# A change to a kernel

A Trainium2 kernel in raw Bass. Each change is traced through the code before it is run; then its result is given, and at the end why.

## The inputs

From the reference program:

~~~python
kernel_name = 'mk_recurrent_d1_jaxref_r2_0768df'
_drawn_inputs = setup_inputs
def setup_inputs(seed: int=0):
    np.random.seed(seed)
    _w = jnp.asarray
    def _L0_attn_setup():
        import jax, jax.numpy as jnp
        import numpy as np
        B, T, D, R = (8, 1024, 1024, 4)
        key = jax.random.key(seed)
        ks = jax.random.split(key, 9)
        u = jax.random.normal(ks[0], (B, T, D), dtype=jnp.float32)
        a = 3.0 + 0.2 * jax.random.uniform(ks[1], (D,), dtype=jnp.float32)
        b = 0.02 * jax.random.normal(ks[2], (D,), dtype=jnp.float32)
        c = 0.02 * jax.random.normal(ks[3], (D,), dtype=jnp.float32)
        d = 0.02 * jax.random.normal(ks[4], (D,), dtype=jnp.float32)
        gate_w = jax.random.normal(ks[5], (D, D), dtype=jnp.float32) / np.float32(np.sqrt(D))
        gate_b = jnp.zeros((D,), dtype=jnp.float32)
        d_lr_u = 0.02 * jax.random.normal(ks[6], (D, R), dtype=jnp.float32)
        d_lr_v = 0.02 * jax.random.normal(ks[7], (R, D), dtype=jnp.float32)
        return {'u': u, 'a': a, 'b': b, 'c': c, 'd': d, 'gate_w': gate_w, 'gate_b': gate_b, 'd_lr_u': d_lr_u, 'd_lr_v': d_lr_v}
    _L0_attn_in = _L0_attn_setup()
    def _L0_ffn_setup():
        import jax, jax.numpy as jnp
        import numpy as np
        TOP_K = 2
        key = jax.random.key(seed)
        ks = jax.random.split(key, 5)
        B, S, D, INTER, E = (4, 1024, 1024, 1024, 8)
        x = jax.random.normal(ks[0], (B, S, D), dtype=jnp.float32)
        w1 = jax.random.normal(ks[1], (INTER, D), dtype=jnp.float32) * (1.0 / np.sqrt(D))
        w3 = jax.random.normal(ks[2], (INTER, INTER), dtype=jnp.float32) * (1.0 / np.sqrt(INTER))
        w2 = jax.random.normal(ks[3], (D, INTER), dtype=jnp.float32) * (1.0 / np.sqrt(INTER))
        wr = jax.random.normal(ks[4], (E, D), dtype=jnp.float32) * (1.0 / np.sqrt(D))
        return {'x': x, 'w1': w1, 'w3': w3, 'w2': w2, 'wr': wr}
    _L0_ffn_in = _L0_ffn_setup()
    _d = {'L0_attn_u': _L0_attn_in['u'], 'L0_attn_a': _L0_attn_in['a'], 'L0_attn_b': _L0_attn_in['b'], 'L0_attn_c': _L0_attn_in['c'], 'L0_attn_d': _L0_attn_in['d'], 'L0_attn_gate_w': _L0_attn_in['gate_w'], 'L0_attn_gate_b': _L0_attn_in['gate_b'], 'L0_attn_d_lr_u': _L0_attn_in['d_lr_u'], 'L0_attn_d_lr_v': _L0_attn_in['d_lr_v'], 'L0_ffn_w1': _L0_ffn_in['w1'], 'L0_ffn_w3': _L0_ffn_in['w3'], 'L0_ffn_w2': _L0_ffn_in['w2'], 'L0_ffn_wr': _L0_ffn_in['wr']}
    _x0 = _d['L0_attn_u']
    _d['L0_attn_u'] = jax.random.normal(jax.random.fold_in(jax.random.key(seed), 1), (4, 1024, 1024), dtype=_x0.dtype)
    del _x0
    return _d
def setup_inputs(seed=0):
    import zlib
    import numpy as np
    out = dict(_drawn_inputs(seed))
    spreads = {'L0_attn_gate_b': (0.0, 0.8)}
    factors = {'L0_attn_a': 8.0,
     'L0_attn_b': 8.0,
     'L0_attn_c': 8.0,
     'L0_attn_gate_w': 4.385,
     'L0_attn_d_lr_u': 8.0,
     'L0_attn_d_lr_v': 8.0,
     'L0_ffn_w1': 7.842,
     'L0_ffn_w3': 2.955,
     'L0_ffn_wr': 8.0}
    for name, (base, spread) in spreads.items():
        noise = np.random.default_rng([zlib.crc32(name.encode()), seed]).standard_normal(out[name].shape)
        drawn = base * np.exp(spread * noise) if base else spread * noise
        out[name] = jnp.asarray(drawn.astype(out[name].dtype))
    for name, factor in factors.items():
        out[name] = (out[name] * factor).astype(out[name].dtype)
    return out
~~~

## The kernel

This version passes the check below. Parts that the changes do not touch are left out, as marked.

~~~python
from contextlib import ExitStack
import concourse.bass as bass
from concourse import mybir
P = 128
D = 1024
KT = D // P
TOK = 4096
SEQ = 1024
UT = 1024
HT = 512
E = 8
RANK = 4
EPS = 1e-5
Q = 32
NQ = P // Q
QC = D // NQ
NU = 4
GATE = 4
L2 = 5
NN = L2 + NU
BATCH = (1, 2, 0, 3)
RAW = 2
SOURCE = {L2: 2, L2 + 1: 3, L2 + 2: 0, L2 + 3: 1}
FOLDED = tuple(n for n in SOURCE if SOURCE[n] < RAW)
JOBS = [(u, r) for u in (2, 3, 0, 1) for r in range(KT)] + [("wr", 0)]
JOBS += [("w1", r) for r in range(KT)]
PLACES = 9
BANKS = 5
# ... lines 29 to 31 left out
ALU = mybir.AluOpType
ACT = mybir.ActivationFunctionType
AX = mybir.AxisListType
CA, CB, CC, CD, CG, CU, CV, CW, CN = 0, 8, 16, 24, 32, 40, 72, 104, 360
CHAINS = ((0, 1), (2,), (3, 4), (5, 6))
CHAINS0 = ((0, 1), (3,), (2,), (4,), (5, 6))
OUT_OF = {1: (0, 0), 4: (1, 0), 5: (1, 1), 6: (0, 1)}
AT_OF = {v: k for k, v in OUT_OF.items()}
BLK = {"a": (0, 0), "c": (1, 0), "b": (0, 1), "d": (1, 1)}
LO_PLACE = ("l0", "l1", "f", "b", "c", "a", "d")
X_FROM = ("a", "c", "f", "b", "c", "a", "d")
PLACE = (
# ... lines 44 to 54 left out
         p=(5, 35), h2=(4, 35), h3=(1, 36), h4=(7, 36), h5=(4, 37), h6=(0, 37)),
    dict(a=(1, 38), c=(6, 38), h0=(7, 39), l0=(8, 39), b=(4, 40), d=(3, 40), h1=(0, 41), l1=(2, 41), f=(5, ("p", 5)),
         p=(7, 42), h2=(8, 42), h3=(0, 43), h4=(2, 43), h5=(8, 44), h6=(5, 44)),
    dict(a=(0, 45), c=(4, 45), h0=(2, 46), l0=(6, 46), b=(8, 47), d=(1, 47), h1=(5, 48), l1=(3, 48), f=(7, ("p", 6)),
         p=(2, 49), h2=(6, 49), h3=(5, 50), h4=(3, 50), h5=(6, 51), h6=(7, 51)),
    dict(a=(5, 52), c=(8, 52), h0=(3, 53), l0=(4, 53), b=(6, 54), d=(0, 54), h1=(7, 55), l1=(1, 55), f=(2, ("p", 7)),
         p=(3, 56), h2=(4, 56), h3=(7, 57), h4=(1, 57), h5=(4, 58), h6=(2, 58)),
)
TAIL, TAIL_AFTER = 7, 59
ROW_OF = tuple(Q * q + (0 if q % 2 else Q - E) for q in range(NQ))
class Waits:
    def __init__(self, eng):
        self.eng = eng
        self.seen = {}
    def wait_ge(self, sem, value):
        if value > self.seen.get(id(sem), 0):
            self.seen[id(sem)] = value
            self.eng.wait_ge(sem, value)
def counts(*names):
    return {name: k + 1 for k, name in enumerate(names)}
def lo_place(n, i):
    if 1 < n < GATE and i in (2, 5):
        return x_from(n, i)
    return f"l{i}" if n == 0 and i in (2, 3) else LO_PLACE[i]
def x_from(n, i):
    if 1 < n < GATE and i in (2, 5):
        return {2: "a", 5: "f"}[i]
    return "f" if (n, i) == (0, 3) else X_FROM[i]
def chains(n):
    return CHAINS if n else CHAINS0
def order(n):
    return [i for c in chains(n) for i in c]
def rank(n, i):
    return 7 * n + order(n).index(i)
def layer_of(n):
    return 0 if n < GATE else 1 if n == GATE else 2
TILES = [(n, p, j) for n in range(NN) for p in range(7) for j in range(4)]
def tile_of(t):
    n, p, j = TILES[t]
    return n, order(n)[p], j
HI = counts(*((0, i) for i in (2, 4, 5, 6)), *((n, i) for n in range(1, NN) for i in range(7)))
LO = HI
TS = counts(*((0, k) for k in (2, 4, 1)), *((n, k) for n in range(1, NN) for k in (1, 2, 4, 3)))
SS = counts(*((0, k) for k in (1, 2, 4)), *((w, k) for w in (1, 2) for k in (1, 3, 2, 4)))
WH = counts(*((0, p) for p in (4, 2, 5, 6)), *((1, p) for p in range(5)), (2, 0), (1, 5), (2, 1), (1, 6),
            *((2, p) for p in range(2, 7)))
WO = counts(*((0, p) for p in (2, 4, 5, 6)), *((w, p) for w in (1, 2) for p in range(7)))
LN = counts(*((n, b) for n in range(RAW, GATE) for b in "acbd"))
LQ = counts(*((n, b) for n in range(GATE) for b in "acbd"))
FOLD = counts(*((n, b) for n in FOLDED for b in "acbd"))
PH = counts(*((n, i) for n in range(L2, NN - 1) for i in (1, 4, 5, 6)), *((NN - 1, i) for i in (4, 5, 1, 6)))
GX = counts(*((i, j) for i in OUT_OF for j in range(4)))
MV = counts(*(2 * u + h for u in (2, 3, 0, 1) for h in range(2)))
BACK = (counts(*range(RAW, GATE)), counts(*range(RAW, GATE), *((n, h) for n in FOLDED for h in range(2))))
PIECES = {"a": 4, "c": 2}
PART = counts(*((b, k) for b in "ac" for k in range(PIECES[b])))
HALVES = (slice(0, 2), slice(2, 4))
def program(nc, x, xT, xa, wB, w11, w1, wr, w2T, small, out):
# ... lines 113 to 130 left out
    xh_d = nc.dram_tensor("xh_d", (2, 2, P, 4, HT), F32).ap()
    H_d = nc.dram_tensor("H_d", (NU, 2, 2, P, 4, HT), F32).ap()
    sw_d = nc.dram_tensor("sw_d", (E, 1), F32).ap()
    mv_d = nc.dram_tensor("mv_d", (2 * NU, 2, HT), F32).ap()
    with ExitStack() as ctx:
        def sb(name, shape, dt=F32):
            return ctx.enter_context(nc.sbuf_tensor(name, shape, dt))
        def ps(name, shape):
            return ctx.enter_context(nc.psum_tensor(name, shape, F32))
        def sem(name):
            return ctx.enter_context(nc.semaphore(name))
        def both(name):
            with nc.sbuf_tensor(name + "f", [P, 4, HT], F32) as f:
                pass
            return f, sb(name + "r", [P, 4, HT], F32R)
        with nc.sbuf_tensor("w2f", [P, KT, D], F32) as w2f:
            pass
        W = [(both(f"wh{p}"), both(f"wl{p}")) for p in range(7)]
        X = []
        for q in range(PLACES):
            if q == TAIL:
                with nc.sbuf_tensor("tail", [P, 4, HT], F32) as tail:
                    pass
            X.append(both(f"x{q}"))
        s1 = sb("s1", [P, 4, HT])
        u3 = sb("u3", [P, 4, HT])
        rows = sb("rows", [P, 2, D])
        bcs = [sb(f"bc{h}", [P, 2, HT]) for h in range(2)]
        cst = sb("cst", [P, CN])
        L = sb("L", [P, TOK // P, E])
        lg = sb("lg", [P, KT * Q])
        mhalf = sb("mhalf", [P, 4])
        iota = sb("iota", [P, E])
        mvu = sb("mvu", [P, 2 * NU, Q])
        nm = sb("nm", [P, 1])
        acs = sb("acs", [P, 2 * NU, 2, 4])
        ws = sb("ws", [P, KT])
        wrs = sb("wrs", [P, 1])
        sw = sb("sw", [P, E])
        hb = sb("hb", [P, KT])
        aa = sb("aa", [P, KT])
# ... lines 172 to 179 left out
        def w_f(p, part):
            return W[p][part][0][:, :, :]
        def w_r(p, part):
            return W[p][part][1][:, :, :]
        def w_from(w, p):
            return {0: w_f(2, 1), 1: w_f(6, 1), 2: w_f(6, 0)}.get(p, w_f(p, 1)) if w == 0 else w_f(p, 1)
        def piece(buf, c0, m, n):
            return buf[:, c0:c0 + m * n].rearrange("p (m n) -> p m n", n=n)
# ... lines 188 to 192 left out
        rest = piece(routes, 512, TOK // P, E)
        top = piece(routes, 768, 2, TOK // P)
        g12 = piece(routes, 832, 2, TOK // P)
        dl, th = routes[:, 896:928], routes[:, 928:960]
        tag = routes[:, 960:992]
        Gt, Gi, pr = piece(st0, 128, KT, E), piece(st0, 192, KT, E), piece(st0, 256, KT, RANK)
        xt = rows[:, :, :].rearrange("p a n -> p (a n)").rearrange("p (t n) -> p t n", n=HT)
        wr32 = cst[:, CW:CW + KT * Q].rearrange("p (k e) -> p k e", e=Q)
        tb = tail[:, :, :].rearrange("p a n -> p (a n)")
        o32 = [tb[:, c + Q:c + 5 * Q] for c in (0, 5 * Q)]
        y8, x8, fin = tb[:, 512:768], tb[:, 768:1024], tb[:, 1024:1280]
        gate8 = u3[:, 0, 0:QC]
        yt = lg[:, 0:KT * Q].rearrange("p (k e) -> p k e", e=Q)
        main = [ps(f"main{i}", [P, HT]) for i in range(BANKS)]
        lgp = [ps(f"lgp{i}", [P, HT]) for i in range(2)]
        spare = ps("spare", [P, HT])
        acc = [lgp[1], spare]
        s_row = [sem(f"s_row{i}") for i in range(2)]
        s_pl = [sem(f"s_pl{i}") for i in range(PLACES)]
        s_wl = [sem(f"s_wl{i}") for i in range(7)]
        s_cst = sem("s_cst")
        s_po = sem("s_po")
        s_pz = sem("s_pz")
        s_xs = [sem(f"s_xs{b}") for b in "acbd"]
        s_ln = sem("s_ln")
        s_dv = sem("s_dv")
        s_hi = sem("s_hi")
        s_lo = sem("s_lo")
        s_t = sem("s_t")
        s_x0 = {b: [sem(f"s_x0{b}{k}") for k in range(PIECES[b])] for b in "ac"}
        s_w0 = {b: [sem(f"s_w0{b}{k}") for k in range(PIECES[b])] for b in "ac"}
        s_xh0 = sem("s_xh0")
# ... lines 225 to 229 left out
        s_td = sem("s_td")
        s_hq = sem("s_hq")
# ... lines 232 to 253 left out
        s_lq = sem("s_lq")
        s_rt = sem("s_rt")
# ... lines 256 to 272 left out
        s_x8 = sem("s_x8")
        s_oz = sem("s_oz")
        s_ft = sem("s_ft")
        s_fm = sem("s_fm")
        s_fe = sem("s_fe")
        s_fin = sem("s_fin")
        s_cp = sem("s_cp")
        s_out = sem("s_out")
        rows8 = [slice(Q * q, Q * q + E) for q in range(NQ)]
        last8 = [slice(r, r + E) for r in ROW_OF]
        def job_buf(q):
            return rows[:, q % 2, :]
        def job_loaded(on, q):
            on.wait_ge(s_row[q % 2], 16 * (q // 2 + 1))
        def job_done(on, q):
            on.wait_ge(s_st2, q + 1)
        def part(v, b, k):
            m = 4 // PIECES[b]
            return v[:, k * m:(k + 1) * m, :]
        def xf(n, name):
            return X[PLACE[n][name][0]][0][:, :, :]
        def xr(n, name):
            return X[PLACE[n][name][0]][1][:, :, :]
        def in_group(v, q):
            return v.rearrange("p (j q i) -> p q j i", q=NQ, i=Q)[:, q, :, :]
        def done(g):
            return 4 * (g + 1)
        def vacated(on, n, name):
# ... lines 301 to 307 left out
            elif was == "T1":
                on.wait_ge(s_t, TS[(0, 1)])
                on.wait_ge(s_lq, LQ[(0, "b")])
            elif isinstance(was, tuple):
                for j in range(4):
# ... lines 313 to 315 left out
        def raw_in(on, n, b):
            if n == 0 and b in "ac":
                for s in s_x0[b]:
                    on.wait_ge(s, 16)
            elif RAW <= n < GATE:
                on.wait_ge(s_ln, LN[(n, b)])
            elif n in FOLDED:
                on.wait_ge(s_fs, FOLD[(n, b)])
            else:
                loaded_in(on, n, b)
        def loaded_in(on, n, b):
            q, v = loads[(n, b)]
            on.wait_ge(s_pl[q], v)
        def x_in(on, n, i):
            on.wait_ge(s_lo, LO[(n, i)])
        def w_in(on, w, i):
            if w == 0 and i < 2:
                b = "ac"[i]
                on.wait_ge(s_wo0, PART[(b, PIECES[b] - 1)])
            elif w == 0 and i == 3:
                on.wait_ge(s_wz, 2)
            else:
                on.wait_ge(s_wo, WO[(w, i)])
        def part_in(on, b, k):
            on.wait_ge(s_xo0, PART[(b, k)])
            on.wait_ge(s_wo0, PART[(b, k)])
        def mm(n, i, j):
            return 4 * rank(n, i) + j + 1
        def pv(n, i, j):
            return 20 * n + 4 * (i - 2) + j + 1
        def pa(n, i, j):
            return 8 * n + 4 * i + j + 1
        def sl(n, i, j):
            return 12 * (n - RAW) + 4 * (i - 4) + j + 1
        def c_buf(n, i, j):
            if i == 1 and n >= L2:
                return xf(n, "p")[:, j, :]
            if i in (1, 5):
                return u3[:, j, :]
            if i == 6:
                return s1[:, j, :]
            return xf(n, "o")[:, j, :] if n < L2 else xt[:, j, :]
        def c_ready(on, n, i, j):
            if i == 1:
                on.wait_ge(s_pa, pa(n, i, j))
            elif n < RAW:
                on.wait_ge(s_pv, pv(n, i, j))
            else:
                on.wait_ge(s_sl, sl(n, i, j))
        def c_gone(on, n, i, j):
            if n < GATE:
                if i in (1, 5):
                    on.wait_ge(s_su[j], 32 * n + (16 if i == 1 else 32))
                elif i == 6:
                    on.wait_ge(s_ss[j], 16 * n + 16)
                else:
                    on.wait_ge(s_sg[j], 16 * n + 16)
            elif n == GATE:
                on.wait_ge(s_gx, GX[(i, j)])
            else:
                on.wait_ge(s_ph, PH[(n, i)])
        def bank_free(on, n, i, j):
            was = before_in_bank[(n, i, j)]
            if was is None:
                return
            if was[1] < 2:
                on.wait_ge(s_pa, pa(*was))
            elif was[:2] == (0, 3):
                on.wait_ge(s_p3, was[2] + 1)
            else:
                on.wait_ge(s_pv, pv(*was))
# ... lines 387 to 397 left out
        FB = [b for b in range(BANKS) if b not in ending][0]
        made8 = [main[FB][:, 0:P], lgp[0][:, 0:P]]
# ... lines 400 to 404 left out
        def _(eng):
            on = Waits(eng)
            def row(q):
                if q >= 2:
                    job_done(on, q - 2)
                of, r = JOBS[q]
                if of == "wr":
                    src = wr
                elif of == "w1":
                    src = w1[r * P:(r + 1) * P, :]
                else:
                    r0 = BATCH[of] * SEQ + r * P
                    src = x[r0:r0 + P, :]
                eng.dma_start(job_buf(q)[0:E, :] if of == "wr" else job_buf(q), src).then_inc(s_row[q % 2], 16)
            def sums_out():
                job_done(on, JOBS.index(("wr", 0)))
                eng.dma_start(sw_d, wrs[0:E, :]).then_inc(s_sws, 16)
            def sums_back():
                on.wait_ge(s_sws, 16)
                eng.dma_start(sw[:, :], sw_d.rearrange("e o -> (o e)").partition_broadcast(P)).then_inc(s_swl, 16)
            def first_block(b, k):
                src = xa[k] if b == "a" else part(xT[BATCH[0], 1, 0], b, k)
                eng.dma_start(part(xf(0, b), b, k), src).then_inc(s_x0[b][k], 16)
            def first_weights(b, k):
                src = w11[k] if b == "a" else part(wB[0, 0, 1], b, k)
                eng.dma_start(part(w_from(0, "ac".index(b)), b, k), src).then_inc(s_w0[b][k], 16)
            def weights(w, p, o, k):
                if w:
                    on.wait_ge(s_mm, done(7 * ((GATE, L2)[w - 1] - 1) + p))
                eng.dma_start(w_f(p, 1), wB[w, o - 1, k - 1]).then_inc(s_wl[p], 16)
# ... lines 435 to 448 left out
            def save(b):
                raw_in(on, RAW, b)
                kh, h = BLK[b]
                eng.dma_start(xh_d[kh, h], xf(RAW, b)).then_inc(s_xs["acbd".index(b)], 16)
            def stats_out(s):
                on.wait_ge(s_mvs, MV[s])
                to = mv_d[s].rearrange("r (t q i) -> q (r t) i", q=NQ, i=Q)
                for q in range(NQ):
                    eng.dma_start(to[q], mvs[Q * q:Q * q + 8, :]).then_inc(s_mvd, 16)
# ... lines 458 to 470 left out
            def gated(i, j):
                k = GX[(i, j)] - 1
                if k < 4:
                    job_done(on, len(JOBS) - 1)
                else:
                    on.wait_ge(s_gx, k - 3)
                o, h = OUT_OF[i]
                eng.dma_start(xt[:, k % 4, :], xh_d[o, h, :, j, :]).then_inc(s_xt[k % 4], 16)
            def copy(s):
                r0, r1 = max(E, s * P), (s + 1) * P
                eng.dma_start(out[r0:r1, :], x[r0:r1, :]).then_inc(s_cp, 16)
# ... lines 482 to 487 left out
            load(0, "d")
            eng.dma_start(cst[:, :], small).then_inc(s_cst, 16)
            weights(0, 4, 2, 2)
            row(0)
            row(1)
            for t in range(4, len(TILES)):
# ... lines 494 to 550 left out
                    sums_out()
                if n == GATE - 1 and at == (3, 0):
                    sums_back()
                if (n, p, j) in save_at:
                    save(save_at[(n, p, j)])
                if n == NN - 1:
                    if at == (3, 0):
                        on.wait_ge(s_oz, 1)
                        for q in range(NQ):
                            eng.dma_start(x8[last8[q], :], x[0:E, q * QC:(q + 1) * QC]).then_inc(s_x8, 16)
                    if at == (3, 1):
                        on.wait_ge(s_mm, done(7 * (NN - 1) + 1))
                        for r in range(2):
                            eng.dma_start(w2f[:, 4 * r:4 * r + 4, :],
                                          w2T.rearrange("(k p) n -> p k n", p=P)[:, 4 * r:4 * r + 4, :]).then_inc(s_w2, 16)
                    if at == (3, 2):
                        on.wait_ge(s_oz, 1)
                        on.wait_ge(s_yt, 1)
                        for q in range(NQ):
                            for g in range(NQ):
                                eng.dma_start(y8[last8[q], :].rearrange("e (k c) -> e k c", c=P)[:, :, Q * g:Q * (g + 1)],
                                              yt[rows8[g], 2 * q:2 * q + 2, :]).then_inc(s_ye, 16)
            on.wait_ge(s_fin, 2)
            eng.dma_start(out[0:E, 0:2 * QC].rearrange("e (q c) -> q e c", c=QC),
                          fin[ROW_OF[0]:ROW_OF[0] + 2 * E, :]).then_inc(s_out, 16)
            on.wait_ge(s_cp, 16 * (TOK // P))
            on.wait_ge(s_out, 16 * 2)
        @block.gpsimd
        def _(eng):
            on = Waits(eng)
            eng.memset(mhalf[:, :], -0.5).then_inc(s_po, 1)
            eng.iota(iota[:, :], pattern=[[-1, E]], base=E, channel_multiplier=0,
                     allow_small_or_imprecise_dtypes=True).then_inc(s_po, 1)
            eng.memset(mvu[:, :, 8:Q], 0.0).then_inc(s_po, 1)
            count = [3]
            def link(ins):
                count[0] += 1
                ins.then_inc(s_po, 1)
                on.wait_ge(s_po, count[0])
            def deviations(s):
                job_done(on, 4 * MV[s] - 1)
                eng.tensor_scalar(mvu[:, s, 0:4], acs[:, s, 0, :], 1.0 / D, None, ALU.mult)
                link(eng.tensor_scalar(mvu[:, s, 4:8], acs[:, s, 1, :], 1.0 / D, EPS, ALU.mult, ALU.add))
                eng.tensor_tensor(mvu[:, s, 4:8], mvu[:, s, 4:8], mhalf[:, :], ALU.pow).then_inc(s_mv, 1)
            for s in MV:
                deviations(s)
            on.wait_ge(s_ln, LN[(GATE - 1, "d")])
            eng.memset(Pz, 0.0).then_inc(s_pz, 1)
            eng.memset(y[:, :, E:Q], 0.0).then_inc(s_y, 1)
            on.wait_ge(s_mm, done(TAIL_AFTER))
            eng.memset(tb[:, 0:D + QC], 0.0).then_inc(s_oz, 1)
        @block.scalar
        def _(eng):
            on = Waits(eng)
            count = [0]
            def link(ins):
                count[0] += 1
                ins.then_inc(s_ac, 1)
                on.wait_ge(s_ac, count[0])
            on.wait_ge(s_po, 1)
            eng.activation(nm[:, :], mhalf[:, 0:1], ACT.Silu)
            def row_sums(q):
# ... lines 613 to 625 left out
            def first_block(b, k):
                on.wait_ge(s_x0[b][k], 16)
                eng.activation(part(xr(0, "h" + "01"[b == "c"]), b, k), part(xf(0, b), b, k), ACT.Copy).then_inc(s_xh0, 1)
            def first_weights(b, k):
                p = "ac".index(b)
                on.wait_ge(s_w0[b][k], 16)
                if (b, k) == ("a", 0):
                    eng.activation(w_r(0, 0)[:, 0, 0:2 * P], w_from(0, 0)[:, 0, 0:2 * P], ACT.Copy).then_inc(s_wc, 1)
                    eng.activation(w_r(0, 0)[:, 0, 2 * P:HT], w_from(0, 0)[:, 0, 2 * P:HT], ACT.Copy).then_inc(s_wh0, 1)
                    return
                eng.activation(part(w_r(p, 0), b, k), part(w_from(0, p), b, k), ACT.Copy).then_inc(s_wh0, 1)
            def high3(e):
                vacated(on, 0, "h3")
                on.wait_ge(s_td, e + 1)
                of = HALVES[e]
                eng.activation(xr(0, "h3")[:, of, :], xf(0, "f")[:, of, :], ACT.Copy).then_inc(s_hq, 1)
            def weights3(e):
                on.wait_ge(s_sd, e + 1)
                of = HALVES[e]
                eng.activation(w_r(3, 0)[:, of, :], w_f(3, 1)[:, of, :], ACT.Copy).then_inc(s_wq, 1)
            def activated(n, b):
                on.wait_ge(s_fd, FOLD[(n, b)])
                eng.activation(xf(n, b), xf(n, b), ACT.Silu, scale=-1.0).then_inc(s_fs, 1)
            def high(n, i):
                vacated(on, n, f"h{i}")
                if i in (0, 1, 6):
                    raw_in(on, n, x_from(n, i))
                else:
                    on.wait_ge(s_t, TS[(n, {2: 2, 3: 3, 4: 4, 5: 1}[i])])
                eng.activation(xr(n, f"h{i}"), xf(n, x_from(n, i)), ACT.Copy).then_inc(s_hi, 1)
            def weights(w, p):
                if p in (0, 1, 4):
                    on.wait_ge(s_wl[p], wloads[(w, p)])
                else:
                    on.wait_ge(s_s, SS[(w, {5: 1, 2: 2, 3: 3, 6: 4}[p])])
                if (w, p) == (0, 6):
                    on.wait_ge(s_wo, WO[(0, 2)])
                eng.activation(w_r(p, 0), w_from(w, p), ACT.Copy).then_inc(s_wh, 1)
            def evict(n, i, j):
                bk = main[bank[(n, i, j)]][:, :]
                if i == 0:
                    on.wait_ge(s_mm, mm(n, i, j))
                    if n:
                        c_gone(on, n - 1, 6, j)
                    eng.activation(s1[:, j, :], bk, ACT.Copy).then_inc(s_pa, 1)
                elif (n, i) == (0, 3):
                    on.wait_ge(s_mm, mm(n, i, j))
                    c_gone(on, 0, 1, j)
                    eng.activation(u3[:, j, :], bk, ACT.Copy).then_inc(s_p3, 1)
                elif i == 1:
                    on.wait_ge(s_mm, mm(n, i, j))
                    if n >= L2:
                        vacated(on, n, "p")
                    elif n:
                        c_gone(on, n - 1, 5, j)
                    if n == GATE:
                        on.wait_ge(s_hb, 1)
                        eng.activation(c_buf(n, i, j), bk, ACT.Tanh, bias=hb[:, j:j + 1], scale=0.5).then_inc(s_pa, 1)
                    elif n < RAW:
                        eng.activation(c_buf(n, i, j), bk, ACT.Copy).then_inc(s_pa, 1)
                    else:
                        eng.activation(c_buf(n, i, j), bk, ACT.Silu).then_inc(s_pa, 1)
                elif i in OUT_OF and n >= RAW:
                    on.wait_ge(s_pv, pv(n, i, j))
                    c, o = c_buf(n, i, j), OUT_OF[i][0]
                    if n == GATE:
                        on.wait_ge(s_hb, 1)
                        eng.activation(c, c, ACT.Tanh, bias=hb[:, 4 * o + j:4 * o + j + 1], scale=0.5).then_inc(s_sl, 1)
                    else:
                        eng.activation(c, c, ACT.Silu).then_inc(s_sl, 1)
            def store(n, i, j):
                if n < GATE and i in OUT_OF:
                    c_ready(on, n, i, j)
                    o, h = OUT_OF[i]
                    eng.dma_start(H_d[n, o, h, :, j, :], c_buf(n, i, j)).then_inc(
                        s_ss[j] if i == 6 else s_sg[j] if i == 4 else s_su[j], 16)
# ... lines 702 to 715 left out
            for t in range(4, len(TILES)):
# ... lines 717 to 752 left out
                if at == (0, 0) and n == GATE:
                    on.wait_ge(s_cst, 16)
                    eng.activation(hb[:, :], cst[:, CG:CG + KT], ACT.Copy, scale=0.5).then_inc(s_hb, 1)
                    eng.activation(aa[:, :], cst[:, CA:CA + KT], ACT.Tanh).then_inc(s_hb, 1)
                if at == (1, 0) and n == GATE:
                    on.wait_ge(s_dl, 1)
# ... lines 759 to 792 left out
                    if at == (4, 0):
                        weights(n - 3, 6)
                if (n, p, j) in job_at:
                    row_sums(job_at[(n, p, j)])
            evict(NN - 1, 6, 3)
            for e in range(2):
                on.wait_ge(s_fm, e + 1)
                eng.activation(gate8[:, e * P:(e + 1) * P], made8[e], ACT.Silu).then_inc(s_fe, 1)
            on.wait_ge(s_fin, 2)
            eng.dma_start(out[0:E, 2 * QC:4 * QC].rearrange("e (q c) -> q e c", c=QC),
                          fin[ROW_OF[2]:ROW_OF[2] + 2 * E, :]).then_inc(s_out, 16)
        @block.tensor
        def _(eng):
            on = Waits(eng)
            def three(o, sh, sl_, mh, ml, first, last):
                eng.matmul(o, sh, mh, start=first, stop=False, skip_group_check=True)
                eng.matmul(o, sh, ml, start=False, stop=False, skip_group_check=True)
                return eng.matmul(o, sl_, mh, start=False, stop=last, skip_group_check=True)
            def warm(idle, times):
                on.wait_ge(s_one, 1)
                for q in range(times):
                    eng.matmul(idle[:, q % 4 * P:(q % 4 + 1) * P], ones, ones, start=True, stop=True)
            def first_product(k):
# ... lines 816 to 833 left out
                for j in range(4):
                    ins = eng.matmul(out_of[j], wl[:, k, js[j]], xh[:, k, :], start=False, stop=False, skip_group_check=True)
                    if k == 3:
                        ins.then_inc(s_mm, 1)
            def second_product(k):
                xh, xl = xr(0, "h1"), xr(0, "l1")
                wh, wl = w_r(1, 0), w_r(1, 1)
                part_in(on, "c", k * PIECES["c"] // 4)
                for j in range(4):
                    bank_free(on, 0, 1, j)
                    js = slice(j * P, (j + 1) * P)
                    ins = three(main[bank[(0, 1, j)]][:, :], wh[:, k, js], wl[:, k, js], xh[:, k, :], xl[:, k, :],
                                False, k == 3)
                    if k == 3:
                        ins.then_inc(s_mm, 1)
            def product(n, i, j):
                w = layer_of(n)
# ... lines 851 to 859 left out
                for k in range(4):
# ... lines 861 to 866 left out
                    else:
                        ins = three(o, xh[:, k, js], xl[:, k, js], wh[:, k, :], wl[:, k, :], first, last)
                ins.then_inc(s_mm, 1)
            def logits(n, b):
                kh, h = BLK[b]
                on.wait_ge(s_cst, 16)
                raw_in(on, n, b)
                if n and kh == 0:
                    on.wait_ge(s_rt, 2 * n + h - 1)
                for k in range(4):
                    for q in range(NQ):
                        ins = eng.matmul(lgp[h][Q * q:Q * (q + 1), 0:P].rearrange("p (j i) -> p j i", i=Q),
                                         wr32[:, 4 * kh + k, :], in_group(xf(n, b)[:, k, :], q),
                                         start=(kh == 0 and k == 0), stop=(kh == 1 and k == 3))
                ins.then_inc(s_lq, 1)
            def aggregate(n, i, of):
                o, h = OUT_OF[i]
                on.wait_ge(s_pz, 2)
                on.wait_ge(s_rt, 2 * NU)
                u = SOURCE[n]
                for j in of:
                    c_ready(on, n, i, j)
                    for q in range(NQ):
                        ins = eng.matmul(acc[o][Q * q:Q * (q + 1), 0:P].rearrange("p (k i) -> p k i", i=Q),
                                         Pz[:, 8 * u + 4 * h + j, :], in_group(c_buf(n, i, j), q),
                                         start=(n == L2 and h == 0 and j == 0), stop=(n == NN - 1 and h == 1 and j == 3))
                return ins
            def last_product(o, e):
                on.wait_ge(s_w2, 32)
                on.wait_ge(s_ft, 2 - o)
                on.wait_ge(s_pv, pv(*fb_user[FB]))
                on.wait_ge(s_yt, 1)
                for k in range(4 * o, 4 * o + 4):
                    for q in range(NQ):
                        c, r = Q * (k + 1 + k // 4) - (ROW_OF[q] - Q * q), q * QC + P * e
                        ins = eng.matmul(made8[e][Q * q:Q * (q + 1), :], tb[:, c:c + Q], w2f[:, k, r:r + P],
                                         start=(k == 4), stop=(k == 3))
                return ins
            warm(spare, 8)
            for k in range(4):
                first_product(k)
            for k in range(4):
                second_product(k)
            for t in range(7, len(TILES)):
                n, p, j = TILES[t]
                at = (p, j)
                if (n, p) != (0, 1):
                    product(*tile_of(t))
                if n == 0:
                    if at == (1, 3):
                        for b in "acbd":
                            logits(0, b)
                if n in (1, 2, 3) and at == (0, 3):
                    for b in "acbd":
                        logits(n, b)
                if n == L2 and at == (3, 2):
                    on.wait_ge(s_um, 1)
                    on.wait_ge(s_one, 1)
                    on.wait_ge(s_rt, 2 * NU)
                    eng.matmul(lgp[0][:, 0:RANK], ones, prs[:, :], start=True, stop=True).then_inc(s_at, 1)
                if n > L2 and at == (0, 1):
                    for i in (1, 4, 5, 6):
                        aggregate(n - 1, i, range(4)).then_inc(s_ph, 1)
            for i in (4, 5, 1, 6):
                aggregate(NN - 1, i, range(4)).then_inc(s_ph, 1)
# ... lines 932 to 936 left out
        def _(eng):
            on = Waits(eng)
            count = [0]
            def link(ins):
                count[0] += 1
                ins.then_inc(s_dv, 1)
                on.wait_ge(s_dv, count[0])
            def tt(o, a, b, op):
                return eng.tensor_tensor(o, a, b, op)
            def stats_turned(s):
                on.wait_ge(s_mv, MV[s])
                on.wait_ge(s_po, 3)
                if MV[s] > 1:
                    on.wait_ge(s_mvd, 16 * NQ * (MV[s] - 1))
                eng.transpose(mvs[:, :], mvu[:, s, :]).then_inc(s_mvs, 1)
            def first_block(b, k):
                if (b, k) == ("a", 0):
                    on.wait_ge(s_xd, 1)
                else:
                    on.wait_ge(s_xh0, PART[(b, k)] - 1)
                h = "01"[b == "c"]
                tt(part(xr(0, "l" + h), b, k), part(xf(0, b), b, k), part(xr(0, "h" + h), b, k).bitcast(F32),
                   ALU.subtract).then_inc(s_xo0, 1)
            def first_weights(b, k):
                on.wait_ge(s_wh0, PART[(b, k)])
                if (b, k) == ("a", 0):
                    on.wait_ge(s_wc, 1)
                p = "ac".index(b)
                tt(part(w_r(p, 1), b, k), part(w_from(0, p), b, k), part(w_r(p, 0), b, k).bitcast(F32),
                   ALU.subtract).then_inc(s_wo0, 1)
            def difference(e):
                for b in "bd":
                    raw_in(on, 0, b)
                of = HALVES[e]
                tt(xf(0, "f")[:, of, :], xf(0, "d")[:, of, :], xf(0, "b")[:, of, :], ALU.subtract).then_inc(s_td, 1)
            def low3(e):
                on.wait_ge(s_hq, e + 1)
                vacated(on, 0, "l3")
                of = HALVES[e]
                tt(xr(0, "l3")[:, of, :], xf(0, "f")[:, of, :], xr(0, "h3")[:, of, :].bitcast(F32),
                   ALU.subtract).then_inc(s_lz, 1)
            def weights_difference(e):
                for s in s_w0["a"]:
                    on.wait_ge(s, 16)
                on.wait_ge(s_wl[5], wloads[(0, 5)])
                of = HALVES[e]
                tt(w_f(3, 1)[:, of, :], w_f(2, 1)[:, of, :], w_f(5, 1)[:, of, :], ALU.subtract).then_inc(s_sd, 1)
            def low_weights3(e):
                on.wait_ge(s_wq, e + 1)
                of = HALVES[e]
                tt(w_r(3, 1)[:, of, :], w_f(3, 1)[:, of, :], w_r(3, 0)[:, of, :].bitcast(F32), ALU.subtract).then_inc(s_wz, 1)
            def normalize(n, b):
                h = BLK[b][1]
                loaded_in(on, n, b)
                on.wait_ge(s_bc[h], 16 * BACK[h][n])
                mean, rstd = (bcs[h][:, r, :].unsqueeze(1).to_broadcast([P, 4, HT]) for r in range(2))
                link(tt(xf(n, b), xf(n, b), mean, ALU.subtract))
                tt(xf(n, b), xf(n, b), rstd, ALU.mult).then_inc(s_ln, 1)
            def fold(n, b):
                kh, h = BLK[b]
                v = xf(n, b)
                loaded_in(on, n, b)
                on.wait_ge(s_bc[1], 16 * BACK[1][(n, h)])
                job_done(on, len(JOBS) - 1)
                mean, rstd = bcs[1][:, 0, :], bcs[1][:, 1, :].unsqueeze(1).to_broadcast([P, 4, HT])
                for j in range(4):
                    o = 4 * kh + j
                    ins = eng.scalar_tensor_tensor(v[:, j, :], mean, ws[:, o:o + 1], v[:, j, :], ALU.mult, ALU.subtract)
                link(ins)
                tt(v, v, rstd, ALU.mult).then_inc(s_fd, 1)
# ... lines 1007 to 1079 left out
            def w_sum(w, k):
                def lo_of(p):
                    return w_f(p, 1)
                if k == 1:
                    if w == 0:
                        on.wait_ge(s_sd, 2)
                        on.wait_ge(s_wl[4], wloads[(0, 4)])
                        tt(lo_of(5), lo_of(5), lo_of(4), ALU.add).then_inc(s_s, 1)
                    else:
                        for p in (3, 4):
                            on.wait_ge(s_wl[p], wloads[(w, p)])
                        on.wait_ge(s_mm, done(7 * ((GATE, L2)[w - 1] - 1) + 5))
                        tt(lo_of(5), lo_of(3), lo_of(4), ALU.add).then_inc(s_s, 1)
                elif k == 3:
                    on.wait_ge(s_wl[2], wloads[(w, 2)])
                    on.wait_ge(s_s, SS[(w, 1)])
                    tt(lo_of(3), lo_of(2), lo_of(3), ALU.subtract).then_inc(s_s, 1)
                elif k == 2:
                    on.wait_ge(s_s, SS[(w, 1)])
                    if w:
                        on.wait_ge(s_s, SS[(w, 3)])
                    tt(w_from(w, 2), lo_of(5), lo_of(2), ALU.subtract).then_inc(s_s, 1)
                else:
                    on.wait_ge(s_s, SS[(w, 2)])
                    if w == 0:
                        on.wait_ge(s_wo0, PART[("c", 1)])
                    else:
                        on.wait_ge(s_wl[6], wloads[(w, 6)])
                    tt(lo_of(6), lo_of(6), w_from(w, 2), ALU.subtract).then_inc(s_s, 1)
            def low_weights(w, p):
                on.wait_ge(s_wh, WH[(w, p)])
                if p == 2:
                    on.wait_ge(s_s, SS[(w, 4 if w else 2)])
                elif p == 5:
                    on.wait_ge(s_s, SS[(w, 2)])
                elif p == 4:
                    on.wait_ge(s_s, SS[(w, 1)])
                tt(w_r(p, 1), w_from(w, p), w_r(p, 0).bitcast(F32), ALU.subtract).then_inc(s_wo, 1)
            def evict(n, i, j):
                if i < 2 or (n, i) == (0, 3):
                    return
                bk = main[bank[(n, i, j)]][:, :]
                on.wait_ge(s_mm, mm(n, i, j))
                old = s1[:, j, :]
                dst = old
                if i == 2:
                    on.wait_ge(s_pa, pa(n, 0, j))
                elif i == 3:
                    on.wait_ge(s_pv, pv(n, 2, j))
                    if n < L2:
                        c_gone(on, n, 1, j)
                    else:
                        c_gone(on, n - 1, 5, j)
                    dst = u3[:, j, :]
                elif i == 4:
                    if n < L2:
                        vacated(on, n, "o")
                    elif n == L2:
                        on.wait_ge(s_gx, 16)
                    else:
                        c_gone(on, n - 1, 4, j)
                    dst = c_buf(n, 4, j)
                    if n == 0:
                        on.wait_ge(s_pv, pv(0, 3, j))
                        old = u3[:, j, :]
                elif i == 5:
                    old = u3[:, j, :]
                    dst = old
                    on.wait_ge(s_pv, pv(n, 3, j))
                tt(dst, old, bk, ALU.add).then_inc(s_pv, 1)
            def upper(j):
                on.wait_ge(s_p3, j + 1)
                on.wait_ge(s_pv, pv(0, 2, j))
                tt(u3[:, j, :], u3[:, j, :], s1[:, j, :], ALU.add).then_inc(s_pv, 1)
            def gated(i, j):
                k = GX[(i, j)] - 1
# ... lines 1156 to 1163 left out
                if h == 0 and j == 3:
                    link(ins)
                    ins = eng.tensor_scalar(ug8[:, 4 * o:4 * o + 4, :], first8, 0.5, None, ALU.mult)
                ins.then_inc(s_gx, 1)
            def logits_turned(c):
                on.wait_ge(s_lq, 2 * (c + 1))
                on.wait_ge(s_rt, c)
                flat = lg[:, 0:P]
                link(eng.transpose(flat, lgp[c % 2][:, 0:P]))
                eng.tensor_copy(L[:, 4 * c:4 * c + 4, :], flat.rearrange("p (j e) -> p j e", e=Q)[:, :, 0:E]).then_inc(s_rt, 1)
            def logits_normalized():
                on.wait_ge(s_rt, 2 * NU)
                on.wait_ge(s_swl, 16)
                on.wait_ge(s_mv, len(MV))
                for s in range(2 * RAW):
                    of = L[:, 4 * s:4 * s + 4, :]
                    mean, rstd = (mvu[:, s, 4 * e:4 * e + 4].unsqueeze(2).to_broadcast([P, 4, E]) for e in range(2))
                    part_ = piece(lg[:, 0:P], 32 * s, 4, E)
                    link(tt(part_, mean, sw[:, :].unsqueeze(1).to_broadcast([P, 4, E]), ALU.mult))
                    link(tt(of, of, part_, ALU.subtract))
                    link(tt(of, of, rstd, ALU.mult))
            def each(v):
                return v.unsqueeze(2).to_broadcast([P, TOK // P, E])
            def two_greatest():
                on.wait_ge(s_rt, 2 * NU)
                on.wait_ge(s_ln, LN[(GATE - 1, "d")])
                number = iota[:, :].unsqueeze(1).to_broadcast([P, TOK // P, E])
                of = L[:, :, :]
                for r in range(2):
# ... lines 1193 to 1197 left out
                    if r == 0:
                        link(eng.scalar_tensor_tensor(rest, chosen[0], -3.0e38, of, ALU.mult, ALU.add))
                        of = rest
                tt(dl, top[:, 0, :], top[:, 1, :], ALU.subtract).then_inc(s_dl, 1)
            def shares():
                on.wait_ge(s_th, 1)
                on.wait_ge(s_pz, 1)
                eng.tensor_scalar(g12[:, 0, :], th, 0.5, 0.5, ALU.mult, ALU.add)
                link(eng.tensor_scalar(g12[:, 1, :], th, -0.5, 0.5, ALU.mult, ALU.add))
                tt(chosen[0], chosen[0], each(g12[:, 0, :]), ALU.mult)
                link(tt(chosen[1], chosen[1], each(g12[:, 1, :]), ALU.mult))
                tt(Pz[:, :, 0:E], chosen[0], chosen[1], ALU.add).then_inc(s_pz, 1)
            def mean_of_gated():
                on.wait_ge(s_cst, 16)
                on.wait_ge(s_gx, 16)
                link(tt(um[:, :], us[:, 0, :], us[:, 1, :], ALU.add))
                link(eng.tensor_scalar(um[:, :], um[:, :], 0.5 / SEQ, None, ALU.mult))
                du = cst[:, CU:CU + KT * RANK].rearrange("p (k r) -> p k r", r=RANK)
                link(tt(pr[:, :, :], du, um[:, :].unsqueeze(2).to_broadcast([P, KT, RANK]), ALU.mult))
                eng.tensor_reduce(prs[:, :], pr[:, :, :].rearrange("p k r -> p r k"), AX.X, ALU.add).then_inc(s_um, 1)
            def attention():
                on.wait_ge(s_at, 1)
                link(eng.tensor_copy(rr[:, :], lgp[0][:, 0:RANK]))
                dv = cst[:, CV:CV + KT * RANK].rearrange("p (k r) -> p k r", r=RANK)
                link(tt(pr[:, :, :], dv, rr[:, :].unsqueeze(1).to_broadcast([P, KT, RANK]), ALU.mult))
                link(eng.tensor_reduce(de[:, :], pr[:, :, :], AX.X, ALU.add))
                link(eng.scalar_tensor_tensor(de[:, :], de[:, :], 1.0 / max(1.0, float(RANK)), cst[:, CD:CD + KT],
                                              ALU.mult, ALU.add))
                on.wait_ge(s_hb, 2)
                link(eng.tensor_copy(Gt[:, :, 0], aa[:, :]))
                for t in range(1, E):
                    link(tt(Gt[:, :, t], Gt[:, :, t - 1], aa[:, :], ALU.mult))
                link(eng.tensor_copy(Gi[:, :, :], Gt[:, :, :]))
                link(eng.tensor_scalar(Gi[:, :, 0], Gt[:, :, 0], 1e-6, None, ALU.max))
                link(eng.reciprocal(Gi[:, :, :], Gi[:, :, :]))
                def col(c0):
                    return cst[:, c0:c0 + KT].unsqueeze(2).to_broadcast([P, KT, E])
                y8s = y[:, :, 0:E]
                link(tt(y8s, ug8[:, :, :], col(CB), ALU.mult))
                link(tt(y8s, y8s, Gi[:, :, :], ALU.mult))
                for t in range(1, E):
                    link(tt(y[:, :, t], y[:, :, t], y[:, :, t - 1], ALU.add))
                link(tt(y8s, y8s, Gt[:, :, :], ALU.mult))
                link(tt(y8s, y8s, col(CC), ALU.mult))
                link(tt(ug8[:, :, :], ug8[:, :, :], de[:, :].unsqueeze(2).to_broadcast([P, KT, E]), ALU.mult))
                link(tt(y8s, y8s, ug8[:, :, :], ALU.add))
                on.wait_ge(s_y, 1)
                eng.transpose(yt[:, :, :].rearrange("p k e -> p (k e)"), y[:, :, :].rearrange("p k e -> p (k e)")).then_inc(s_yt, 1)
            def aggregate_turned(o):
                on.wait_ge(s_ph, PH[(NN - 1, 5 if o else 6)])
                on.wait_ge(s_oz, 1)
                eng.transpose(o32[o], acc[o][:, 0:P]).then_inc(s_ft, 1)
            eng.memset(ones, 1.0).then_inc(s_one, 1)
            on.wait_ge(s_x0["a"][0], 16)
            eng.tensor_copy(part(xr(0, "h0"), "a", 0), part(xf(0, "a"), "a", 0)).then_inc(s_xd, 1)
            for k in range(PIECES["a"]):
                first_block("a", k)
# ... lines 1255 to 1267 left out
            for t in range(4, len(TILES)):
# ... lines 1269 to 1386 left out
                    stats_turned(turned_at[(n, p, j)])
                if n == GATE:
                    if at == (0, 1):
                        two_greatest()
                    if at == (2, 1):
                        shares()
                if n == L2:
                    if at == (1, 2):
                        mean_of_gated()
                    if at == (5, 2):
                        attention()
            evict(NN - 1, 6, 3)
            aggregate_turned(1)
            aggregate_turned(0)
            on.wait_ge(s_x8, 16 * NQ)
            on.wait_ge(s_ye, 16 * NQ * NQ)
            for e in range(2):
                of = slice(e * P, (e + 1) * P)
                on.wait_ge(s_fe, e + 1)
                link(tt(fin[:, of], gate8[:, of], y8[:, of], ALU.mult))
                tt(fin[:, of], fin[:, of], x8[:, of], ALU.add).then_inc(s_fin, 1)
def kernel(**inputs):
    import numpy as np
# ... lines 1410 to 1413 left out
    def rows(v):
        return np.ascontiguousarray(v.reshape(KT, P, -1).transpose(1, 0, 2).reshape(P, -1))
    def blocks(w):
        return w.reshape(2, HT, 2, 4, P).transpose(0, 2, 4, 3, 1)
# ... lines 1418 to 1431 left out
    args = [nc.dram_tensor(n, a.shape, mybir.dt.from_np(a.dtype), kind="ExternalInput").ap() for n, a in arrays.items()]
    out = nc.dram_tensor("out", (TOK, D), F32, kind="ExternalOutput").ap()
# ... lines 1434 to 1437 left out
~~~

## The check

Each version is built for the chip and then run in the instruction-level simulator with its race detector on. The run must end, and the outputs must be finite and agree with the reference within bounds. A version can fail by a data race, a semaphore race, a deadlock, NaN or inf, wrong values, a read of memory that it has not written, or a refusal by the build. The simulator fills memory that was never written with NaN and refuses most reads of bytes that still belong to an earlier tile. The race detector takes semaphore waits and drains, with what follows from them, as order. Queue order serves between TensorE's matmuls and transposes, except in the row-tile case below; on another engine it does not order a compute instruction's write after an earlier compute instruction's read, whatever the distance. It also counts as data races, when nothing orders them, two engines on one PSUM bank and 32-partition quadrant, reads included; two matmuls from different row tiles of one tiling mode into one bank and quadrant; and two Pool instructions in which different Q7 cores both read or both write the same 16 partitions, the cores being counted from each operand's start partition. A wait on an engine's compute instruction covers its earlier compute instructions. Most reads of SBUF or PSUM bytes last written under another tensor's name are refused, padding included.

## Change 1, to the kernel above

~~~diff
--- before.py
+++ after.py
@@ -159,6 +159,7 @@
         cst = sb("cst", [P, CN])
         L = sb("L", [P, TOK // P, E])
         lg = sb("lg", [P, KT * Q])
+        wr2 = sb("wr2", [P, KT, Q], F32R)
         mhalf = sb("mhalf", [P, 4])
         iota = sb("iota", [P, E])
         mvu = sb("mvu", [P, 2 * NU, Q])
@@ -212,6 +213,7 @@
         s_wl = [sem(f"s_wl{i}") for i in range(7)]
         s_cst = sem("s_cst")
         s_po = sem("s_po")
+        s_wr2 = sem("s_wr2")
         s_pz = sem("s_pz")
         s_xs = [sem(f"s_xs{b}") for b in "acbd"]
         s_ln = sem("s_ln")
@@ -582,7 +584,11 @@
             eng.iota(iota[:, :], pattern=[[-1, E]], base=E, channel_multiplier=0,
                      allow_small_or_imprecise_dtypes=True).then_inc(s_po, 1)
             eng.memset(mvu[:, :, 8:Q], 0.0).then_inc(s_po, 1)
-            count = [3]
+            on.wait_ge(s_cst, 16)
+            eng.tensor_copy(wr2[:, :, :], wr32).then_inc(s_po, 1)
+            on.wait_ge(s_po, 4)
+            eng.tensor_tensor(wr2[:, :, E:2 * E], wr32[:, :, 0:E], wr2[:, :, 0:E].bitcast(F32), ALU.subtract).then_inc(s_wr2, 1)
+            count = [4]
             def link(ins):
                 count[0] += 1
                 ins.then_inc(s_po, 1)
@@ -873,6 +879,19 @@
                 raw_in(on, n, b)
                 if n and kh == 0:
                     on.wait_ge(s_rt, 2 * n + h - 1)
+                if h == 0:
+                    on.wait_ge(s_wr2, 1)
+                    if n:
+                        x_in(on, n, kh)
+                    for k in range(4):
+                        for part_ in ("h", "l"):
+                            of = xr(n, f"{part_}{kh}")
+                            for q in range(NQ):
+                                ins = eng.matmul(lgp[h][0:Q, 0:P].rearrange("p (j i) -> p j i", i=Q), wr2[:, 4 * kh + k, :], in_group(of[:, k, :], q),
+                                                 start=(kh == 0 and k == 0 and part_ == "h"),
+                                                 stop=(kh == 1 and k == 3 and part_ == "l"))
+                    ins.then_inc(s_lq, 1)
+                    return
                 for k in range(4):
                     for q in range(NQ):
                         ins = eng.matmul(lgp[h][Q * q:Q * (q + 1), 0:P].rearrange("p (j i) -> p j i", i=Q),
@@ -1170,7 +1189,11 @@
                 on.wait_ge(s_rt, c)
                 flat = lg[:, 0:P]
                 link(eng.transpose(flat, lgp[c % 2][:, 0:P]))
-                eng.tensor_copy(L[:, 4 * c:4 * c + 4, :], flat.rearrange("p (j e) -> p j e", e=Q)[:, :, 0:E]).then_inc(s_rt, 1)
+                flat = flat.rearrange("p (j e) -> p j e", e=Q)
+                if c % 2:
+                    eng.tensor_copy(L[:, 4 * c:4 * c + 4, :], flat[:, :, 0:E]).then_inc(s_rt, 1)
+                else:
+                    tt(L[:, 4 * c:4 * c + 4, :], flat[:, :, 0:E], flat[:, :, E:2 * E], ALU.add).then_inc(s_rt, 1)
             def logits_normalized():
                 on.wait_ge(s_rt, 2 * NU)
                 on.wait_ge(s_swl, 16)
~~~

### Trace

1. Hunks in order.
 - SBUF `wr2`, [128, 8, 32] F32R, 1024 bytes per partition.
 - Semaphore `s_wr2`.
 - GpSimd: a wait on `s_cst`, a copy `wr32` to `wr2`, a subtract into columns E:2E, and `count` 3 to 4.
 - TensorE `logits`, h == 0: F32R products from `xr` h/l tiles into `lgp[0][0:Q, 0:P]`.
 - VectorE `logits_turned`: even c adds columns 0:8 and 8:16 into `L`; odd c copies as before.

2. Space. Printed: W 14 × 8192, X 9 × 8192, s1, u3 and rows 3 × 8192, bcs 2 × 4096, which is 221184 bytes. The small printed tensors add 4952 bytes before the change, giving 226136 of 229376. `wr2` brings 227160 and leaves 2216 bytes. Lines 172 to 179, which allocate further small buffers, are left out, so the total cannot be formed. No refusal is derived here.

3. GpSimd instructions. `wr32` lies in `cst`, loaded by `eng.dma_start(cst[:, :], small).then_inc(s_cst, 16)`, and `on.wait_ge(s_cst, 16)` stands before the copy. Does the subtract read stale `wr2`? The copy brings `s_po` to 4 and `on.wait_ge(s_po, 4)` precedes the subtract, so Pool-to-Pool order is explicit. `link` then starts from 4: its first increment makes 5 and waits for 5. Other waiters ask for 1 (scalar) and 3 (vector), which the three unchanged earlier increments still meet. All operands are in SBUF, so the Pool ban on PSUM is not touched.

4. Contents of `wr2`. Columns 0:8 hold the rounded router weights, 8:16 the residual, 16:32 the rounded `small` padding. All 32 columns are written by the copy first. TensorE waits `s_wr2` ≥ 1, and that instruction follows the copy, so both are covered. Could the wait block for ever? The sync queue issues `cst` before its tile loop, and the Pool wait depends on nothing from TensorE. No cycle appears.

5. Operand readiness. For n = 0, `h0,l0` and `h1,l1` feed `first_product` and `second_product`, already issued; the latter waits through `part_in`. For n = 1..3, `x_in(on, n, kh)` waits `LO[(n, 0)]` or `LO[(n, 1)]`, keys that exist. Readiness holds on the printed lines, with part of `first_product` left out.

6. Do `h0,l0` survive until the logits? In the unchanged loop, `logits(n, b)` comes at at == (0, 3) for n = 1..3, just after the fourth tile of product (n, 0), whose `s_mm` reaches done(7n). The printed table for n = 6 frees p=(7,42) and h2=(8,42): the places of h0 and l0, group 42 = (6, 0). With that pattern at n = 1, ScalarE or VectorE could write those places after done(7), while the new logits still read them. The rows for n < 4 and most of `vacated` are left out, so this remains a possible data race, not an established one.

7. Output region. The old line, still used for h = 1, writes `lgp[h][Q * q:Q * (q + 1), 0:P]`: q = 0 to partitions 0:32, q = 1 to 32:64, q = 2 to 64:96, q = 3 to 96:128. The new line writes `lgp[h][0:Q, 0:P]` for every q. Shapes agree: stationary [128, 32], moving [128, 4, 32], output [32, 4, 32]. But `in_group(of[:, k, :], q)` chooses different tokens for each q, so four token groups meet on the same 32 × 128 elements.

8. Trip by hand, n = 0, b = "a", kh = 0, k = 0, part "h". q = 0 has start=True and writes quadrant 0. q = 1 also has start=True: by the Trainium skill's PSUM page it clears the bits of the bank in the written quadrant and overwrites. q = 2 and q = 3 do likewise, leaving only q = 3's first term. From part "l" on, start is False and every q adds. A middle trip, k = 2, adds all four groups. At the last, kh = 1, k = 3, part "l", the four matmuls carry stop=True. The sum in partitions 0:32 mixes tokens from four groups and lacks three first terms. Partitions 32:128 receive nothing from this branch. These calls also omit `skip_group_check=True`; whether a group check objects to a repeated start is not shown.

9. The reader. `logits_turned(0)` waits `s_lq` ≥ 2, met after blocks a and c, then runs `eng.transpose(flat, lgp[c % 2][:, 0:P])`: bank `lgp[0]`, all 128 partitions, 128 columns. Who wrote partitions 32:128 before? Printed writers of `lgp[0]` are the logits, the `lgp[0][:, 0:RANK]` matmul at n == L2, and `made8[1]` at the end; both of the latter come long after. The printed `warm(spare, 8)` writes another bank, and `acc` names `lgp[1]` and `spare`. So on printed lines the transpose reads PSUM never written, 96 partitions of it. Lines 816 to 833 could hold a `warm` call on another bank; they are left out and not assumed.

10. Consequence if those bytes were defined. The VectorE transpose works in 32 × 32 blocks, so block rows q = 1..3 supply partitions 32:128 of `flat`. `tt(L[:, 4 * c:4 * c + 4, :], flat[:, :, 0:E], flat[:, :, E:2 * E], ALU.add)` puts them into L, and the top-two choice uses them. Values would be wrong for c = 0 and c = 2 even without NaN.

11. The remaining add. `flat` comes from `lg`, and `link` waits for the transpose before the add reads it. Two SBUF inputs both start at partition 0, so the quadrant hazard does not arise. The branch's `s_lq` increment matches one per block, so LQ counts hold; banks 0 and 1 stay separate for parity.

12. Weighing. The collapsed output partitions are certain on every schedule. Wrong values rank second, should an unseen line have filled that bank; the possible race over `h0,l0` of step 6 ranks third, and a group check or space refusal lower. The forecast is a failure by a read of memory that was never written.

Verdict before the run: it reads memory that it has not written, or goes out of bounds (chance of passing: 2 in 100).

### Result

The version failed with a data race.

~~~text
RaceCondition: Single-core race (core 0)
WRITE(x2r) without proper synchronization with prior op READ(x2r) which is PE instruction #105, but this WRITE is only synchronized with PE instructions through #56.
Prior Instruction I-1540 :  PE Matmult wait:S[s_wr2]>=1 out=[dt.float32@lgp0_set:[[512, 32], [1, 128]]] in=[dt.float32r@x2r_set:[[2048, 128], [128, 4], [1, 32]], dt.float32r@wr2_set:[[256, 128], [1, 32]]] start_tensor_calc=True stop_tensor_calc=False tile_size=(128, 32) tile_position=(0, 0) 
Current Instruction I-515 : ACT Activation wait:S[s_td]>=1 out=[dt.float32r@x2r_set:[[2048, 128], [1, 1024]]] in=[dt.float32@x8f_set:[[2048, 128], [1, 1024]], 0, 1, 0] func=ActivationFunctionType.Copy  update:S[s_hq]++1
~~~

## Trying a fix

Step 6 suspected this reuse only for n = 1..3; the message shows it at n = 0. ACT #I-515 waits `s_td` and updates `s_hq`: it is `high3(0)`, writing `x2r`. PE #105 is the first new logits matmul, reading `h0` there: 8 warm matmuls plus 48 and 48 product matmuls precede it. The ACT wait covers PE through #56, the end of `first_product`. The switch from raw blocks to `xr` made these reads outlast the products that release the places. A repair must read `h0,l0` before product 0's last increment and `h1,l1` before product 1's, at every n; existing `s_mm` waits then cover every likely reuse. Steps 7 to 10 also stand: swapping operands puts all tokens in 128 partitions without column tiles.

~~~diff
--- before.py
+++ after.py
@@ -887,8 +887,8 @@
                         for part_ in ("h", "l"):
                             of = xr(n, f"{part_}{kh}")
-                            for q in range(NQ):
-                                ins = eng.matmul(lgp[h][0:Q, 0:P].rearrange("p (j i) -> p j i", i=Q), wr2[:, 4 * kh + k, :], in_group(of[:, k, :], q),
-                                                 start=(kh == 0 and k == 0 and part_ == "h"),
-                                                 stop=(kh == 1 and k == 3 and part_ == "l"))
+                            for j in range(4):
+                                ins = eng.matmul(lgp[h][:, Q * j:Q * (j + 1)], of[:, k, P * j:P * (j + 1)], wr2[:, 4 * kh + k, :],
+                                                 start=(kh == 0 and k == 0 and part_ == "h" and j == 0),
+                                                 stop=(kh == 1 and k == 3 and part_ == "l"), skip_group_check=True)
                     ins.then_inc(s_lq, 1)
                     return
@@ -924,6 +924,11 @@
             warm(spare, 8)
             for k in range(4):
+                if k == 3:
+                    part_in(on, "a", k)
+                    logits(0, "a")
                 first_product(k)
             for k in range(4):
+                if k == 3:
+                    logits(0, "c")
                 second_product(k)
             for t in range(7, len(TILES)):
@@ -934,8 +939,10 @@
                 if n == 0:
                     if at == (1, 3):
-                        for b in "acbd":
+                        for b in "bd":
                             logits(0, b)
+                if n in (1, 2, 3) and at == (0, 2):
+                    logits(n, "a")
                 if n in (1, 2, 3) and at == (0, 3):
-                    for b in "acbd":
+                    for b in "cbd":
                         logits(n, b)
                 if n == L2 and at == (3, 2):
@@ -1189,5 +1196,8 @@
                 on.wait_ge(s_rt, c)
                 flat = lg[:, 0:P]
-                link(eng.transpose(flat, lgp[c % 2][:, 0:P]))
+                if c % 2:
+                    link(eng.transpose(flat, lgp[c % 2][:, 0:P]))
+                else:
+                    link(eng.tensor_copy(flat, lgp[c % 2][:, 0:P]))
                 flat = flat.rearrange("p (j e) -> p j e", e=Q)
                 if c % 2:
~~~

Both operand reads now precede the last increments of their products, so waits on those products cover them. The swapped matmuls fill all 128 partitions in the layout that the old transpose produced; one start clears the bank and the other columns then overwrite. The `s_lq` order stays a, c, b, d. Remaining risks are a cycle through the earlier `s_rt` or `s_wr2` wait, a rule on interleaved column groups, and reduced logit precision changing a choice. Chance of passing: 62 in 100.

The patched version passed the check.

The run confirms the reordered reads and the swapped operands together, on the simulator and not on a chip; no hunk was tested alone. The patch cures the fault and keeps the F32R logits, but the last step of `first_product` now waits for `s_wr2`. "A repair must read" is too strong: an `s_lq` wait before `high3` writes would order this pair too. Cover for other reuses rests on left-out lines of `vacated` and `PLACE`.

## Why change 1 failed

The deciding rule is the check's: only semaphore waits and drains, with what follows from them, order a write after an earlier read on another engine. Before the change the logits read `xf(n, b)`, so the last reader of h0 was `first_product`, which the write's wait covered; `s_td` comes from VectorE, and no wait in the printed `difference`, which raises it, is on TensorE. The Trainium skill's architecture overview says engines run independently and unsynchronized access to the same memory is a real hazard.

The trace in hindsight. Step 6 asked the right question, whether h0 and l0 survive until the logits, but only for n = 1..3. Step 5 treated n = 0 as a matter of readiness and never asked who writes those places next. Its readiness is true, but whether the operands stay after `first_product` was left unasked. The printed order leaves room for a write: all of `second_product` stood between `first_product` and `logits(0, b)`, and `high3` calls `vacated(on, 0, "h3")` before overwriting a place. The row of `PLACE` for n = 0 is left out, and there the message names the place.

Step 12 ranked the race over h0 and l0, as step 6 had it for n = 1..3, third and forecast the unwritten PSUM read. Steps 7 and 8 are right that all q write `lgp[h][0:Q, 0:P]`; the printed line says so. Step 10 counts too few affected calls: `logits(n, b)` takes the new branch for n = 0..3, so c = 4 and c = 6 would be wrong as well as c = 0 and c = 2. Whether the read of step 9 was reached the message does not say; it reports the race alone. The patched version lacks that fault: for h == 0 it writes `lgp[h][:, Q * j:Q * (j + 1)]`, all 128 partitions and a separate column range for each j.

To carry over. When a change adds a later reader to a buffer whose place is reused, check for every trip, the special first one included, that the next writer's wait covers the new reader and not only the old last one.
